# Layer-1 router logits: two alternating PSUM accumulators, with the Vector engine's read moved one step later

A Trainium2 kernel in raw Bass, reviewed for correctness before it was run.

## The reference

~~~python
import numpy as np
import jax
import jax.numpy as jnp
def _softmax(x, axis=-1):
    return jax.nn.softmax(x, axis=axis)
def _gelu(x):
    return jax.nn.gelu(x, approximate=True)
def _silu(x):
    return jax.nn.silu(x)
def _sigmoid(x):
    return jax.nn.sigmoid(x)
def _layernorm(x, axis=-1, eps=1e-05):
    m = jnp.mean(x, axis=axis, keepdims=True)
    v = jnp.var(x, axis=axis, keepdims=True)
    return (x - m) / jnp.sqrt(v + eps)
def _scatter_add(tgt, idx, src, axis=0):
    return tgt.at[idx].add(src)
def _segment_sum(src, seg, n):
    return jax.ops.segment_sum(src, seg, n)
kernel_name = 'mk_xattn_ffn_d2_seqx_r4_0787e5'
def setup_inputs(seed: int=0):
    np.random.seed(seed)
    _w = jnp.asarray
    def _rec_inputs():
        import jax
        import jax.numpy as jnp
        _rk = jax.random.key(seed)
        x = -0.0002928 + 1 * jax.random.normal(jax.random.fold_in(_rk, 1), (2, 1024, 256), jnp.float32)
        _lenS = 1024 - jax.random.randint(jax.random.fold_in(_rk, 7), (2,), 0, max(1, 1024 // 4) + 1, jnp.int32)
        _lenS2 = 77 - jax.random.randint(jax.random.fold_in(_rk, 8), (2,), 0, max(1, 77 // 4) + 1, jnp.int32)
        _ctx_1024P = jax.random.normal(jax.random.fold_in(_rk, 11), (2, 16, 256), jnp.float32)
        _ctx_1024c = jax.random.dirichlet(jax.random.fold_in(_rk, 511), 0.3 * jnp.ones((16,), jnp.float32), (2, 77))
        _ctx_1024t = jnp.einsum('bsk,bkd->bsd', _ctx_1024c, _ctx_1024P)
        _ctx_1024t = _ctx_1024t * jax.lax.rsqrt(jnp.mean(jnp.square(_ctx_1024t)) + 1e-12) * 0.953939
        ctx_1024 = -1.39393e-06 + 0.999914 * (_ctx_1024t + 0.3 * jax.random.normal(jax.random.fold_in(_rk, 611), (2, 77, 256), jnp.float32))
        return (x, ctx_1024)
    x, ctx_1024 = _rec_inputs()
    def _L0_xattn_setup():
        import jax, jax.numpy as jnp
        import numpy as np
        EPS = 1e-06
        def rmsnorm(x, scale):
            ms = jnp.mean(jnp.square(x), axis=-1, keepdims=True)
            return x * jax.lax.rsqrt(ms + EPS) * scale
        key = jax.random.key(seed)
        ks = jax.random.split(key, 8)
        B, Q, K, D, H, DH = (2, 512, 512, 256, 16, 64)
        s = 1.0 / np.sqrt(D)
        return {'inputs_q': jax.random.normal(ks[0], (B, Q, D), jnp.float32), 'inputs_kv': jax.random.normal(ks[1], (B, K, D), jnp.float32), 'Wq': jax.random.normal(ks[2], (D, H, DH), jnp.float32) * s, 'Wk': jax.random.normal(ks[3], (D, H, DH), jnp.float32) * s, 'Wv': jax.random.normal(ks[4], (D, H, DH), jnp.float32) * s, 'scale_q': jnp.ones((DH,), jnp.float32), 'scale_k': jnp.ones((DH,), jnp.float32), 'Wo': jax.random.normal(ks[5], (H, DH, D), jnp.float32) * (1.0 / np.sqrt(H * DH)), 'bo': jnp.zeros((D,), jnp.float32)}
    _L0_xattn_all = _L0_xattn_setup()
    _L0_xattn_in = {k: v for k, v in _L0_xattn_all.items() if k in ('Wq', 'Wk', 'Wv', 'scale_q', 'scale_k', 'Wo', 'bo')}
    del _L0_xattn_all
    def _L0_ffn_setup():
        import jax, jax.numpy as jnp
        import numpy as np
        D, H, E, K = (256, 256, 8, 2)
        def _moe(x, router_w, w_in, b_in, w_out, b_out):
            B, S, Dm = x.shape
            T = B * S
            x2 = x.reshape(T, Dm)
            logits = x2 @ router_w
            probs = jax.nn.softmax(logits, axis=-1)
            top_p, top_e = jax.lax.top_k(probs, K)
            flat_e = top_e.reshape(-1)
            flat_p = top_p.reshape(-1)
            tok = jnp.repeat(jnp.arange(T), K)
            order = jnp.argsort(flat_e)
            se, sp, st = (flat_e[order], flat_p[order], tok[order])
            xd = x2[st]
            N = xd.shape[0]
            h = jnp.zeros((N, H), x.dtype)
            for e in range(E):
                m = (se == e)[:, None]
                h = h + jnp.where(m, jax.nn.gelu(xd @ w_in[e] + b_in[e]), 0.0)
            y = jnp.zeros((N, Dm), x.dtype)
            for e in range(E):
                m = (se == e)[:, None]
                y = y + jnp.where(m, h @ w_out[e] + b_out[e], 0.0)
            y = y * sp[:, None]
            out = jnp.zeros((T, Dm), x.dtype).at[st].add(y)
            return out.reshape(B, S, Dm)
        key = jax.random.key(seed)
        ks = jax.random.split(key, 5)
        s = lambda k, shape, scale: jax.random.normal(k, shape, dtype=jnp.float32) * scale
        return {'input_batch': s(ks[0], (2, 128, D), 1.0), 'router_w': s(ks[1], (D, E), D ** (-0.5)), 'w_in': s(ks[2], (E, D, H), D ** (-0.5)), 'b_in': jnp.zeros((E, H), jnp.float32), 'w_out': s(ks[3], (E, H, D), H ** (-0.5)), 'b_out': jnp.zeros((E, D), jnp.float32)}
    _L0_ffn_all = _L0_ffn_setup()
    _L0_ffn_in = {k: v for k, v in _L0_ffn_all.items() if k in ('router_w', 'w_in', 'b_in', 'w_out', 'b_out')}
    del _L0_ffn_all
    def _L1_xattn_setup():
        import jax, jax.numpy as jnp
        import numpy as np
        D1, D2, D3 = (256, 256, 256)
        key = jax.random.key(seed)
        k1, k2, kw, kb = jax.random.split(key, 4)
        x1 = jax.random.normal(k1, (8, 512, D1), dtype=jnp.float32)
        x2 = jax.random.normal(k2, (8, 512, D2), dtype=jnp.float32)
        bound = 1.0 / np.sqrt(D1 + D2)
        W = jax.random.uniform(kw, (D3, D1 + D2), minval=-bound, maxval=bound, dtype=jnp.float32)
        b = jax.random.uniform(kb, (D3,), minval=-bound, maxval=bound, dtype=jnp.float32)
        return {'x1': x1, 'x2': x2, 'W': W, 'b': b}
    _L1_xattn_all = _L1_xattn_setup()
    _L1_xattn_in = {k: v for k, v in _L1_xattn_all.items() if k in ('W', 'b')}
    del _L1_xattn_all
    def _L1_ffn_setup():
        import jax, jax.numpy as jnp
        import numpy as np
        B, S, D, H, E, K = (4, 512, 256, 1024, 8, 2)
        key = jax.random.key(seed)
        ks = jax.random.split(key, 7)
        s_d = 1.0 / np.sqrt(D)
        s_h = 1.0 / np.sqrt(H)
        return {'x': jax.random.normal(ks[0], (B, S, D), dtype=jnp.float32), 'router_w': jax.random.uniform(ks[1], (E, D), jnp.float32, -s_d, s_d), 'router_b': jax.random.uniform(ks[2], (E,), jnp.float32, -s_d, s_d), 'w1': jax.random.uniform(ks[3], (E, H, D), jnp.float32, -s_d, s_d), 'b1': jax.random.uniform(ks[4], (E, H), jnp.float32, -s_d, s_d), 'w2': jax.random.uniform(ks[5], (E, D, H), jnp.float32, -s_h, s_h), 'b2': jax.random.uniform(ks[6], (E, D), jnp.float32, -s_h, s_h)}
    _L1_ffn_all = _L1_ffn_setup()
    _L1_ffn_in = {k: v for k, v in _L1_ffn_all.items() if k in ('router_w', 'router_b', 'w1', 'b1', 'w2', 'b2')}
    del _L1_ffn_all
    return {'x': x, 'ctx_1024': ctx_1024, 'L0_xattn_Wq': _L0_xattn_in['Wq'], 'L0_xattn_Wk': _L0_xattn_in['Wk'], 'L0_xattn_Wv': _L0_xattn_in['Wv'], 'L0_xattn_scale_q': _L0_xattn_in['scale_q'], 'L0_xattn_scale_k': _L0_xattn_in['scale_k'], 'L0_xattn_Wo': _L0_xattn_in['Wo'], 'L0_xattn_bo': _L0_xattn_in['bo'], 'L0_ffn_router_w': _L0_ffn_in['router_w'], 'L0_ffn_w_in': _L0_ffn_in['w_in'], 'L0_ffn_b_in': _L0_ffn_in['b_in'], 'L0_ffn_w_out': _L0_ffn_in['w_out'], 'L0_ffn_b_out': _L0_ffn_in['b_out'], 'L1_xattn_W': _L1_xattn_in['W'], 'L1_xattn_b': _L1_xattn_in['b'], 'L1_ffn_router_w': _L1_ffn_in['router_w'], 'L1_ffn_router_b': _L1_ffn_in['router_b'], 'L1_ffn_w1': _L1_ffn_in['w1'], 'L1_ffn_b1': _L1_ffn_in['b1'], 'L1_ffn_w2': _L1_ffn_in['w2'], 'L1_ffn_b2': _L1_ffn_in['b2']}
def reference(x, ctx_1024, L0_xattn_Wq, L0_xattn_Wk, L0_xattn_Wv, L0_xattn_scale_q, L0_xattn_scale_k, L0_xattn_Wo, L0_xattn_bo, L0_ffn_router_w, L0_ffn_w_in, L0_ffn_b_in, L0_ffn_w_out, L0_ffn_b_out, L1_xattn_W, L1_xattn_b, L1_ffn_router_w, L1_ffn_router_b, L1_ffn_w1, L1_ffn_b1, L1_ffn_w2, L1_ffn_b2):
    import jax
    import jax.numpy as jnp
    def _L0_xattn_ref(inputs_q, inputs_kv, Wq, Wk, Wv, scale_q, scale_k, Wo, bo):
        import jax, jax.numpy as jnp
        import numpy as np
        EPS = 1e-06
        def rmsnorm(x, scale):
            ms = jnp.mean(jnp.square(x), axis=-1, keepdims=True)
            return x * jax.lax.rsqrt(ms + EPS) * scale
        softmax_axis = -1
        q = jnp.einsum('bqd,dhe->bqhe', inputs_q, Wq)
        k = jnp.einsum('bkd,dhe->bkhe', inputs_kv, Wk)
        v = jnp.einsum('bkd,dhe->bkhe', inputs_kv, Wv)
        q = rmsnorm(q, scale_q)
        k = rmsnorm(k, scale_k)
        q = q / jnp.sqrt(jnp.asarray(q.shape[-1], q.dtype))
        attn = jnp.einsum('bqhe,bkhe->bhqk', q, k)
        attn = jax.nn.softmax(attn, axis=softmax_axis)
        x = jnp.einsum('bhqk,bkhe->bqhe', attn, v)
        out = jnp.einsum('bqhe,hed->bqd', x, Wo) + bo
        return out
    def _L0_ffn_ref(input_batch, router_w, w_in, b_in, w_out, b_out):
        import jax, jax.numpy as jnp
        import numpy as np
        D, H, E, K = (256, 256, 8, 2)
        def _moe(x, router_w, w_in, b_in, w_out, b_out):
            B, S, Dm = x.shape
            T = B * S
            x2 = x.reshape(T, Dm)
            logits = x2 @ router_w
            probs = jax.nn.softmax(logits, axis=-1)
            top_p, top_e = jax.lax.top_k(probs, K)
            flat_e = top_e.reshape(-1)
            flat_p = top_p.reshape(-1)
            tok = jnp.repeat(jnp.arange(T), K)
            order = jnp.argsort(flat_e)
            se, sp, st = (flat_e[order], flat_p[order], tok[order])
            xd = x2[st]
            N = xd.shape[0]
            h = jnp.zeros((N, H), x.dtype)
            for e in range(E):
                m = (se == e)[:, None]
                h = h + jnp.where(m, jax.nn.gelu(xd @ w_in[e] + b_in[e]), 0.0)
            y = jnp.zeros((N, Dm), x.dtype)
            for e in range(E):
                m = (se == e)[:, None]
                y = y + jnp.where(m, h @ w_out[e] + b_out[e], 0.0)
            y = y * sp[:, None]
            out = jnp.zeros((T, Dm), x.dtype).at[st].add(y)
            return out.reshape(B, S, Dm)
        return _moe(input_batch, router_w, w_in, b_in, w_out, b_out)
    def _L1_xattn_ref(x1, x2, W, b):
        import jax, jax.numpy as jnp
        import numpy as np
        D1, D2, D3 = (256, 256, 256)
        d1 = x1.shape[-1]
        W1 = W[:, :d1]
        W2 = W[:, d1:]
        part1 = jnp.einsum('bld,ed->ble', x1, W1)
        part2 = jnp.einsum('bld,ed->be', x2, W2) / x2.shape[1]
        return part1 + part2[:, None, :] + b
    def _L1_ffn_ref(x, router_w, router_b, w1, b1, w2, b2):
        import jax, jax.numpy as jnp
        import numpy as np
        B, S, D, H, E, K = (4, 512, 256, 1024, 8, 2)
        Bx, Sx, Dx = x.shape
        x_flat = x.reshape(-1, Dx)
        logits = x_flat @ router_w.T + router_b
        probs = jax.nn.softmax(logits, axis=-1)
        topk_prob, topk_idx = jax.lax.top_k(probs, K)
        y = jnp.zeros_like(x_flat)
        for e in range(E):
            gate = jnp.sum(jnp.where(topk_idx == e, topk_prob, 0.0), axis=-1)
            h = jax.nn.gelu(x_flat @ w1[e].T + b1[e])
            out = h @ w2[e].T + b2[e]
            y = y + gate[:, None] * out
        return y.reshape(Bx, Sx, Dx)
    x = x + _L0_xattn_ref(_layernorm(x, axis=-1), ctx_1024, L0_xattn_Wq, L0_xattn_Wk, L0_xattn_Wv, L0_xattn_scale_q, L0_xattn_scale_k, L0_xattn_Wo, L0_xattn_bo)
    x = x + _L0_ffn_ref(_layernorm(x, axis=-1), L0_ffn_router_w, L0_ffn_w_in, L0_ffn_b_in, L0_ffn_w_out, L0_ffn_b_out)
    x = x + _L1_xattn_ref(_layernorm(x, axis=-1), ctx_1024, L1_xattn_W, L1_xattn_b)
    x = x + _L1_ffn_ref(_layernorm(x, axis=-1), L1_ffn_router_w, L1_ffn_router_b, L1_ffn_w1, L1_ffn_b1, L1_ffn_w2, L1_ffn_b2)
    return x
_drawn_inputs = setup_inputs
def setup_inputs(seed=0):
    import zlib
    import numpy as np
    out = dict(_drawn_inputs(seed))
    spreads = {'L0_xattn_scale_q': (1.0, 0.2),
     'L0_xattn_scale_k': (1.0, 0.2),
     'L0_xattn_bo': (0.0, 0.1),
     'L0_ffn_b_in': (0.0, 0.304),
     'L0_ffn_b_out': (0.0, 0.1)}
    factors = {'L1_xattn_b': 2.947, 'L1_ffn_router_b': 6.667, 'L1_ffn_b1': 8.0, 'L1_ffn_b2': 8.0}
    for name, (base, spread) in spreads.items():
        noise = np.random.default_rng([zlib.crc32(name.encode()), seed]).standard_normal(out[name].shape)
        drawn = base * np.exp(spread * noise) if base else spread * noise
        out[name] = jnp.asarray(drawn.astype(out[name].dtype))
    for name, factor in factors.items():
        out[name] = (out[name] * factor).astype(out[name].dtype)
    return out
~~~

## The kernel before

This version passed the check below.

Parts that the change does not touch are left out, as marked.

~~~python
import math
from contextlib import ExitStack
import concourse.bass as bass
from concourse import mybir
F32, F16, I32, U32 = mybir.dt.float32, mybir.dt.float16, mybir.dt.int32, mybir.dt.uint32
ALU = mybir.AluOpType
ACT = mybir.ActivationFunctionType
AX = mybir.AxisListType
P = 128
RSQRT_SEED = 0x5F3759DF
def product(shape):
    r = 1
    for n in shape:
        r *= n
    return r
def carve(region, at, shape, dt):
    size = 2 if dt == F16 else 4
    end = at + product(shape) * size
    v = region[:, at // 4:(end + 3) // 4]
    if dt != F32:
        v = v.bitcast(dt)
    if len(shape) > 1:
# ... lines 23 to 25 left out
class LayerNorm:
    def __init__(self, n, sem, region, at, ps, D, tiles):
        self.n, self.ps = n, ps
        self.full32, at = carve(region, at, [2, D], F32)
        self.rows, at = carve(region, at, [2, 2 * D], F16)
        self.xT, at = carve(region, at, [2, 2 * D // P, P], F16)
        self.end = at
        self.var = sem(f"ln{n}_variance")
# ... lines 34 to 42 left out
def build(nc, x, ctx_t, wq, wk, wv, scale_q, scale_k, wo, bo, rw0, w_in0, b_in0, w_out0, b_out0,
          cw1_t, cw2_t, cb, rw1_t, rb1, w1_t, b1, w2_t, b2, out):
    T, D = x.shape
    DC = D // P
    NT = T // P
    NB = 2
    L = ctx_t.shape[1] // NB
    DH = scale_q.shape[0]
    HE = wq.shape[1]
    NH = HE // DH
    NP = NH // 2
    PW = 2 * L
    NS = NH * L
    KC = math.ceil(NS / P)
    E = rw0.shape[1]
    H0, H1 = w_in0.shape[2], w1_t.shape[2]
    A = 2
    SW = A * P
    NSLOT = (2 * T + E * (SW - 1)) // SW
    NQ = A * NSLOT
    WS = 64.0
    PS = 1024.0
    LN_EPS, RMS_EPS = 1e-5, 1e-6
    CH = 1024
    NEG = -3.0e38
    VW_FIRST = 12
    VW_STEP = 4
    AHEAD = 2
    RING = 4
    with ExitStack() as ctx:
        def sb(name, shape, dt):
            return ctx.enter_context(nc.sbuf_tensor(name, shape, dt))
        sems = {}
        def sem(name):
            if name not in sems:
                sems[name] = ctx.enter_context(nc.semaphore(name))
# ... lines 79 to 81 left out
        WBR = sb("wb_region", [P, 8192], F32)
        X = sb("x_res", [P, NT, D], F32)
        SLR = sb("slot_region", [P, 4096], F32)
        STG = sb("staging", [P, 2, CH], F32)
# ... lines 86 to 89 left out
        PSUM = ctx.enter_context(nc.psum_tensor("banks", [P, 8, 512], F32))
# ... lines 91 to 137 left out
        wc = sb("wc", [P, 2, DC, D], F16)
        rws = sb("rws", [P, 2, 2, DC, E], F16)
        rbb = sb("rbb", [P, E], F32)
        b_in0_s = sb("b_in0_s", [P, E * (H0 // P)], F32)
        b1_s = sb("b1_s", [P, E * (H1 // P)], F32)
# ... lines 143 to 149 left out
        rs = sb("rs", [P, NH], F32)
        lg = sb("lg", [P, NT, E], F32)
        gates = sb("gates", [P, 2, NT], F32)
        slots = sb("slots", [P, NT, 2], U32)
        index = sb("index", [P, NQ], U32)
        back = lg[:, :, :].rearrange("p t e -> p (t e)")[:, 0:NQ].bitcast(U32)
        expert = sb("expert", [P, 2, NSLOT], I32)
        rows_dram = nc.dram_tensor("normed_rows", [T, 2 * D], F16).ap()
        y_dram = nc.dram_tensor("sorted_y", [NQ * P, D], F32).ap()
        y_token = nc.dram_tensor("token_y", [2 * (T + 1) + NQ * P, D], F32).ap()
        chunks = []
        for dc in range(DC):
            chunks.append((wq[dc * P:(dc + 1) * P, :], wq_h[:, dc, :], wq_l[:, dc, :]))
        chunks.append((cw1_t.rearrange("(c p) n -> p c n", p=P), wc[:, 0, :, :], wc[:, 1, :, :]))
        chunks.append((None, rws[:, 0, :, :, :].rearrange("p a b c -> p (a b c)"),
                       rws[:, 1, :, :, :].rearrange("p a b c -> p (a b c)")))
        PRE = len(chunks)
        per = DC * H0
# ... lines 168 to 172 left out
        B_CH = len(chunks)
# ... lines 174 to 184 left out
        NCH = len(chunks)
        A_CH = 16
        LATE = 2 * (per // CH)
        def scaled(k):
            return k // 2 + 1 if k < NCH - LATE else (NCH - LATE) // 2 + k - (NCH - LATE) + 1
        def staged(k):
            hi = chunks[k][1]
# ... lines 192 to 196 left out
        for layer, (H, wa, wb, b_s) in enumerate(((H0, wb_in, wb_out, b_in0_s), (H1, w1s, w2s, b1_s))):
            m = Moe()
            m.H, m.HC, m.wa, m.wb, m.b = H, H // P, wa, wb, b_s
            m.PARTS = A if layer else 1
            m.HH = m.HC // m.PARTS
            m.LAG = 3 - m.PARTS
            m.rows, at = carve(SLR, 0, [RING, A, 2 * D], F16)
            m.xT, at = carve(SLR, at, [2, 2 * DC, SW], F16)
            m.y, at = carve(SLR, at, [2, A, D], F32)
            if layer == 0:
                m.g, at = carve(W1R, 65536 - 8192, [2, m.HH, SW], F32)
                m.hh, at = carve(W1R, at, [2, m.HC, SW], F16)
                m.hl, at = carve(W1R, at, [2, m.HC, SW], F16)
                m.b2, _ = carve(W2R, 65536 - 8192, [E * D], F32)
            else:
                m.hh, at = carve(WBR, 0, [2, m.HC, SW], F16)
                m.hl, at = carve(WBR, at, [2, m.HC, SW], F16)
                m.g, at = carve(WBR, at, [2, m.HH, SW], F32)
                assert at <= 24576
                m.b2, _ = carve(WBR, 24576, [E * D], F32)
            moes.append(m)
        NG_BUF = 3
        yg, at = carve(WBR, 0, [NG_BUF, 2, D], F32)
        ln2 = LayerNorm(2, sem, WBR, at, half(0, 0), D, NT)
        ln3 = LayerNorm(3, sem, WBR, ln2.end, half(1, 0), D, NT)
        onehot1, at = carve(SLR, 0, [2 * NT, P], F16)
        route1, at = carve(SLR, at, [1600], F32)
        assert ln3.end <= 24576 and at <= 16384
        yg1, _ = carve(WBR, 0, [6, 2, D], F32)
        behind = route1[:, 1040:1040 + NQ]
        routes = [route0, route1]
        onehots = [onehot0, onehot1]
        GP = 4
        groups = [(a, min(a + GP, KC)) for a in range(0, KC, GP)]
        NG = len(groups)
        score_banks = PSUM[:, 3:6, 0:6 * L].rearrange("p b (h k) -> p b h k", k=L)
        SSQ = bank[5][:, 320:320 + NH]
        LOG = bank[5][:, 400:400 + E]
        q_ps = PSUM[:, 1:3, :].rearrange("p b (j t) -> p (b j) t", t=P)
        o_ps = bank[0][:, 0:D]
        c_ps = [bank[6][:, 0:D], bank[7][:, 0:D]]
        FULL = NP // 3
        LAST = slice(FULL * 6, NH)
        def slot_columns(j):
            return bank[7 * (j % 2)].bitcast(F16)[:, 0:2 * DC * SW].rearrange("p (c t) -> p c t", t=SW)
        def slot_banks(j):
            b = 5 if A == 2 else 5 + j % 2
            return PSUM[:, b:b + A, 0:D]
        def hidden(m, u):
            b = 1 + 2 * (u % 2)
            return PSUM[:, b:b + 2, :].rearrange("p b (c t) -> p (b c) t", t=SW)[:, 0:m.HH, :]
        block = ctx.enter_context(nc.Block())
        @block.sync
        def _(sp):
            def load(dst, src, name):
                sp.dma_start(dst, src).then_inc(sem(name), 16)
            def stage(k):
                if k >= 2:
                    sp.wait_ge(sem(f"chunk_lo{k % 2}"), k // 2)
                loaded = sem(f"chunk_loaded{k % 2}")
                src = chunks[k][0]
                if src is None:
                    n = DC * E
                    for layer, w in enumerate((rw0, rw1_t)):
                        sp.dma_start(STG[:, k % 2, layer * n:(layer + 1) * n].rearrange("p (c e) -> p c e", c=DC),
                                     w.rearrange("(c p) e -> p c e", p=P)).then_inc(
                            loaded if layer else sem("router_loaded"), 16)
                    return
                dst = STG[:, k % 2, 0:product(src.shape[1:])]
                if len(src.shape) == 3:
                    dst = dst.rearrange("p (a b) -> p a b", a=src.shape[1])
                if len(src.shape) == 4:
                    dst = dst.rearrange("p (e a b) -> p e a b", e=src.shape[1], a=src.shape[2])
# ... lines 270 to 295 left out
            load(b1_s[:, :], b1, "b1_loaded")
            load(rbb[:, :], rb1.partition_broadcast(P), "rb_loaded")
            sp.wait_ge(sem("vw_done"), NB * KC)
            rows_v = rows_dram.rearrange("(t p) d -> t p d", p=P)
# ... lines 300 to 477 left out
        def _(act):
            s_ = nc.scalar
            def split_hi(k):
# ... lines 481 to 483 left out
                elif len(chunks[k][0].shape) == 4:
                    n = sum(1 for c in range(k % 2, k + 1, 2) if chunks[c][0] is not None and len(chunks[c][0].shape) == 4)
                    act.wait_ge(sem(f"chunk_part{k % 2}"), 16 * n)
                s_.activation(chunks[k][1], staged(k), ACT.Copy, scale=WS).then_inc(sem(f"chunk_hi{k % 2}"), 1)
                if k % 2 == 0 or k >= NCH - LATE:
                    act.wait_ge(sem(f"chunk_hi{k % 2}"), k // 2 + 1)
                    s_.activation(staged(k), staged(k), ACT.Copy, scale=WS).then_inc(sem("chunk_scaled"), 1)
            for j in range(NP):
                act.wait_ge(sem("k_done"), j + 1)
# ... lines 493 to 509 left out
            def vw_hi(n):
                act.wait_ge(sem("vw_done"), n + 1)
                if n >= 4:
                    act.wait_ge(sem("vw_ready"), n - 3)
                s_.activation(vwf[:, n % 4, :], bank[6 + n % 2][:, 0:D], ACT.Copy, scale=WS)
                s_.activation(vw[:, n // KC, n % KC, 0, :], bank[6 + n % 2][:, 0:D], ACT.Copy, scale=WS).then_inc(
                    sem("vw_hi"), 1)
            def norm(o, i):
# ... lines 518 to 530 left out
            def columns(o, i, user):
                act.wait_ge(o.tr, i + 1)
                if i >= 2:
                    act.wait_ge(sem(user), i - 1)
                s_.activation(o.xT[:, i % 2], o.ps, ACT.Copy).then_inc(o.cols, 1)
            def q_hi(i):
                act.wait_ge(sem("q_done"), i + 1)
# ... lines 538 to 540 left out
                if i >= 1:
                    act.wait_ge(sem("ssq_done"), i)
                s_.activation(qsq, q_ps, ACT.Square, scale=1.0 / WS).then_inc(sem("q_sq"), 1)
            def exp(i):
                act.wait_ge(sem("scores_scaled"), i + 1)
                v = pb[i % 3][:, 0:NS]
                s_.activation(v, v, ACT.Exp, scale=1.0 / (WS * WS)).then_inc(sem("exp_done"), 1)
            def pt_hi(i, n):
                a, b = groups[n]
# ... lines 550 to 636 left out
        def _(dve):
# ... lines 638 to 644 left out
            link(v.tensor_tensor(sks[:, 2:3], sks[:, 0:1], sks[:, 1:2], ALU.mult))
            link(v.tensor_scalar(sks[:, 3:4], sks[:, 2:3], WS / math.sqrt(DH), None, ALU.mult))
            dve.wait_ge(sem("ctx_loaded"), 16)
            link(v.tensor_reduce(cmean, ctx_s.rearrange("p c (b k) -> p c b k", b=NB), axis=AX.X, op=ALU.add))
# ... lines 649 to 668 left out
            for part in range(2):
                kp = kv[:, part * half_n:(part + 1) * half_n]
                link(v.tensor_scalar(y.bitcast(I32), kp.bitcast(I32), -0.5, float(RSQRT_SEED), ALU.mult, ALU.add))
                for n in range(3):
                    link(v.tensor_tensor(t, y, y, ALU.mult))
                    link(v.scalar_tensor_tensor(out=t, in0=t, scalar=-0.5, in1=kp, op0=ALU.mult, op1=ALU.mult))
                    link(v.scalar_tensor_tensor(out=y if n < 2 else kp, in0=t, scalar=1.5, in1=y, op0=ALU.add,
                                                op1=ALU.mult))
            v.scalar_tensor_tensor(out=pb[0][:, 0:NS], in0=pb[0][:, 0:NS], scalar=sks[:, 3:4], in1=kv,
                                   op0=ALU.mult, op1=ALU.mult).then_inc(sem("k_normed"), 1)
            for b in range(NB):
# ... lines 680 to 683 left out
                dve.wait_ge(sem("ctx_bias_ready"), b + 1)
                link(v.tensor_scalar(ctx_bias[:, b, 0, :], cb_s[:, b, :], WS, None, ALU.mult))
                link(v.scalar_tensor_tensor(out=ctx_bias[:, b, 1, :], in0=cb_s[:, b, :], scalar=WS,
                                            in1=ctx_bias[:, b, 0, :], op0=ALU.mult, op1=ALU.subtract))
            def k_lo():
# ... lines 689 to 693 left out
            def split_lo(k):
                dve.wait_ge(sem("chunk_hi1"), k // 2 + 1)
                v.scalar_tensor_tensor(out=chunks[k][2], in0=staged(k), scalar=WS, in1=chunks[k][1],
                                       op0=ALU.mult, op1=ALU.subtract).then_inc(sem("chunk_lo1"), 1)
            def norm_lo(o, i):
# ... lines 699 to 714 left out
                if i == 0:
                    dve.wait_ge(sem("kb_ready"), 2)
                if i >= 3:
                    dve.wait_ge(sem("weights_tr"), NG * (i - 2))
                row = pb[i % 3][:, 0:NS].rearrange("p (h k) -> p h k", k=L)
                v.tensor_tensor(row[:, 0:FULL * 6, :].rearrange("p (b h) k -> p b h k", b=FULL), full,
                                mxs[:, 0:FULL * 6].rearrange("p (b h) -> p b h", b=FULL)[:, :, :, None].to_broadcast(
                                    [P, FULL, 6, L]), ALU.subtract)
                v.tensor_tensor(row[:, LAST, :], last, mxs[:, LAST][:, :, None].to_broadcast([P, NH - FULL * 6, L]),
                                ALU.subtract).then_inc(sem("scores_shifted"), 1)
            def sums(i):
                dve.wait_ge(sem("exp_done"), i + 1)
                if i >= 1:
                    dve.wait_ge(sem("weights_ready"), i)
                link(v.tensor_reduce(rs[:, :], pb[i % 3][:, 0:NS].rearrange("p (h k) -> p h k", k=L), axis=AX.X,
                                     op=ALU.add))
                link(v.reciprocal(rs[:, :], rs[:, :]))
                v.tensor_scalar(rs[:, :], rs[:, :], PS, None, ALU.mult).then_inc(sem("row_sums"), 1)
            def pt_lo(i, n):
                a, b = groups[n]
                dve.wait_ge(sem("pt_hi"), NG * i + n + 1)
                v.tensor_tensor(ptl[:, a:b, :], bank[6 + (NG * i + n) % 2][:, 0:(b - a) * P].rearrange(
                    "p (c t) -> p c t", t=P), pth[:, a:b, :], ALU.subtract).then_inc(sem("pt_lo"), 1)
            def q_lo(i):
                dve.wait_ge(sem("q_sq"), i + 1)
                v.tensor_tensor(ql, q_ps, qh, ALU.subtract).then_inc(sem("q_lo"), 1)
            def add_attn(i):
                dve.wait_ge(sem("attn_done"), i + 1)
                dve.wait_ge(ln0.full, i + 1)
                v.scalar_tensor_tensor(out=X[:, i, :], in0=o_ps, scalar=1.0 / (WS * PS), in1=X[:, i, :],
                                       op0=ALU.mult, op1=ALU.add).then_inc(sem("attn_added"), 1)
                dve.wait_ge(sem("attn_added"), i + 1)
            def logits(layer, i):
                dve.wait_ge(sem(f"logits_done{layer}"), i + 1)
                if layer == 0:
                    v.tensor_scalar(lg[:, i, :], LOG, 1.0 / WS, None, ALU.mult).then_inc(sem("logits_read0"), 1)
                else:
                    if i == 0:
                        dve.wait_ge(sem("rb_loaded"), 16)
                    v.scalar_tensor_tensor(out=lg[:, i, :], in0=LOG, scalar=1.0 / WS, in1=rbb[:, :],
                                           op0=ALU.mult, op1=ALU.add).then_inc(sem("logits_read1"), 1)
            for s in range(NT + 9):
                if 0 <= s - 6 < NT:
                    add_attn(s - 6)
                if 0 <= s - 2 < NT:
                    q_lo(s - 2)
                if 1 <= s < NT:
                    if s % (NT // 4) == 0:
                        dve.wait_ge(sem(f"x_loaded{s // (NT // 4)}"), 16)
                    stats(ln0, s)
                if 0 <= s - 6 < NT:
                    stats(ln1, s - 6)
                if 0 <= s - 5 < NT:
                    pt_lo(s - 5, 0)
                    pt_lo(s - 5, 1)
                if 0 <= s - 4 < NT:
                    sums(s - 4)
                if 0 <= s - 5 < NT:
                    pt_lo(s - 5, 2)
                if 0 <= s - 2 < NT:
                    q_ms(s - 2)
                if 0 <= s - 8 < NT:
                    logits(0, s - 8)
                if 0 <= s - 2 < NT:
                    shift(s - 2)
                if s == 0:
                    split_lo(1)
                if s < NT:
                    norm_lo(ln0, s)
                if 0 <= s - 6 < NT:
                    norm_lo(ln1, s - 6)
                if s == 0:
                    k_lo()
                if s == 3:
                    split_lo(3)
                if 0 <= s - 6 < NT and (PRE + s - 6) % 2:
                    split_lo(PRE + s - 6)
            def route(layer):
# ... lines 793 to 802 left out
                counts = r[:, 1216:1216 + 64]
                dve.wait_ge(sem(f"logits_read{layer}"), NT)
                if layer == 0:
                    dve.wait_ge(sem("consts_ready"), 1)
                cur = lg[:, :, :]
                f8 = first8[:, None, :].to_broadcast([P, NT, E])
                for c, m in enumerate((m1, m2)):
# ... lines 810 to 818 left out
                v.tensor_tensor(hot, oh[0], oh[1], ALU.add).then_inc(sem("hot"), 1)
                link(v.tensor_tensor(te(ex), lg[:, :, :], m1[:, :, None].to_broadcast([P, NT, E]), ALU.subtract))
                v.tensor_tensor(m2, m2, m1, ALU.subtract).then_inc(sem("route_shift"), 1)
                dve.wait_ge(sem("counts_done"), layer + 1)
# ... lines 823 to 886 left out
            def slot_cols(layer, j):
                m = moes[layer]
                dve.wait_ge(sem(f"slot_tr{layer}"), j + 1)
                if j >= 2:
                    dve.wait_ge(sem(f"slot_h{layer}"), m.PARTS * (j - 1))
                v.tensor_copy(m.xT[:, j % 2], slot_columns(j)).then_inc(
                    sem(f"slot_cols{layer}"), 1)
            def slot_bias(layer, j, a):
# ... lines 895 to 901 left out
                bias = m.b[:, bass.ds(expert_of[j] * m.HC + a * m.HH, m.HH)]
                v.scalar_tensor_tensor(out=m.g[:, u % 2], in0=hidden(m, u), scalar=1.0 / WS,
                                       in1=bias[:, :, None].to_broadcast([P, m.HH, SW]),
                                       op0=ALU.mult, op1=ALU.add).then_inc(sem(f"h_biased{layer}"), 1)
# ... lines 906 to 912 left out
            def slot_out(layer, j):
                m = moes[layer]
                dve.wait_ge(sem(f"slot_y{layer}"), j + 1)
                if j >= 2:
                    dve.wait_ge(sem(f"y_kept{layer}_{j % 2}"), 16 * (A if layer else 1) * (j // 2))
                b2 = m.b2[:, bass.ds(expert_of[j] * D, D)]
                v.scalar_tensor_tensor(out=m.y[:, j % 2], in0=slot_banks(j), scalar=1.0 / WS,
                                       in1=b2[:, None, :].to_broadcast([P, A, D]),
                                       op0=ALU.mult, op1=ALU.add).then_inc(sem(f"y_ready{layer}"), 1)
            expert_of = {}
            def slots_of(layer):
                dve.wait_ge(sem("b_in0_loaded" if layer == 0 else "b1_loaded"), 16)
                dve.wait_ge(sem(f"b2_loaded{layer}"), 16)
                m = moes[layer]
                for s in range(NSLOT + m.LAG + 2):
                    if 0 <= s - m.LAG - 2 < NSLOT:
                        slot_out(layer, s - m.LAG - 2)
                    if s < NSLOT:
                        slot_cols(layer, s)
                    for a in range(m.PARTS):
                        if 0 <= s - 1 < NSLOT:
                            slot_bias(layer, s - 1, a)
                    for a in range(m.PARTS):
                        if 0 <= s - m.LAG < NSLOT:
                            slot_lo(layer, s - m.LAG, a)
                    k = PRE + A_CH + s
                    if layer == 0 and k < NCH - LATE and k % 2:
                        split_lo(k)
            def combine(layer, i, ring):
                n = ring.shape[1]
                dve.wait_ge(sem(f"y_gathered{layer}_{i % n}"), 32 * (i // n + 1))
                for c in range(2):
                    if c:
                        dve.wait_ge(sem(f"y_used{layer}"), 2 * i + 1)
                    v.scalar_tensor_tensor(out=X[:, i, :], in0=ring[:, i % n, c, :], scalar=gates[:, c, i:i + 1],
                                           in1=X[:, i, :], op0=ALU.mult, op1=ALU.add).then_inc(sem(f"y_used{layer}"), 1)
                dve.wait_ge(sem(f"y_used{layer}"), 2 * i + 2)
            def add_linear(i):
                dve.wait_ge(ln2.full, i + 1)
                dve.wait_ge(sem("linear_done"), i + 1)
                v.scalar_tensor_tensor(out=X[:, i, :], in0=c_ps[i % 2], scalar=1.0 / WS, in1=X[:, i, :],
                                       op0=ALU.mult, op1=ALU.add).then_inc(sem("linear_added"), 1)
            route(0)
            slots_of(0)
            def mark(ins):
                chain[0] += 1
                ins.then_inc(sem("dve_chain"), 1)
                return chain[0]
            for s in range(NT + 8):
                a, b = s - 2, s - 5
                if 0 <= a < NT:
                    dve.wait_ge(sem(f"y_gathered0_{a % NG_BUF}"), 32 * (a // NG_BUF + 1))
                    v.scalar_tensor_tensor(out=X[:, a, :], in0=yg[:, a % NG_BUF, 0, :], scalar=gates[:, 0, a:a + 1],
                                           in1=X[:, a, :], op0=ALU.mult, op1=ALU.add).then_inc(sem("y_used0"), 1)
                if 0 <= b < NT:
                    add_linear(b)
                if 0 <= a < NT:
                    dve.wait_ge(sem("y_used0"), 2 * a + 1)
                    v.scalar_tensor_tensor(out=X[:, a, :], in0=yg[:, a % NG_BUF, 1, :], scalar=gates[:, 1, a:a + 1],
                                           in1=X[:, a, :], op0=ALU.mult, op1=ALU.add).then_inc(sem("y_used0"), 1)
                if 0 <= b < NT:
                    dve.wait_ge(sem("linear_added"), b + 1)
                    stat_b = mark(v.bn_stats(st6[:, ln3.n, :], X[:, b, :]))
                if 0 <= a < NT:
                    dve.wait_ge(sem("y_used0"), 2 * a + 2)
                    stat_a = mark(v.bn_stats(st6[:, ln2.n, :], X[:, a, :]))
                if 0 <= b < NT:
                    if b >= 2:
                        dve.wait_ge(ln3.full, b - 1)
                    dve.wait_ge(sem("dve_chain"), stat_b)
                    stat_b = mark(v.bn_aggr(mv[:, ln3.n, b % 2, :], st6[:, ln3.n, :]))
                if 0 <= a < NT:
                    if a >= 2:
                        dve.wait_ge(ln2.full, a - 1)
                    dve.wait_ge(sem("dve_chain"), stat_a)
                    stat_a = mark(v.bn_aggr(mv[:, ln2.n, a % 2, :], st6[:, ln2.n, :]))
                if 0 <= b < NT:
                    dve.wait_ge(sem("dve_chain"), stat_b)
                    var = mv[:, ln3.n, b % 2, 1:2]
                    v.tensor_scalar_add(var, var, LN_EPS).then_inc(ln3.var, 1)
                if 0 <= a < NT:
                    dve.wait_ge(sem("dve_chain"), stat_a)
                    var = mv[:, ln2.n, a % 2, 1:2]
                    v.tensor_scalar_add(var, var, LN_EPS).then_inc(ln2.var, 1)
                if 0 <= s - 3 < NT:
                    norm_lo(ln2, s - 3)
                if 0 <= s - 6 < NT:
                    norm_lo(ln3, s - 6)
                if 0 <= s - 8 < NT:
                    logits(1, s - 8)
            route(1)
            slots_of(1)
            for i in range(NT):
                combine(1, i, yg1)
        @block.tensor
        def _(pe):
            t = nc.tensor
            def mm(o, a, b, start, stop):
                return t.matmul(o, a, b, start=start, stop=stop)
            def three(o, ah, al, bh, bl, first, last):
                mm(o, ah, bh, first, False)
                mm(o, ah, bl, False, False)
                return mm(o, al, bh, False, last)
            pe.wait_ge(sem("ctx_loaded"), 16)
            pe.wait_ge(sem("wk_loaded"), 16)
            pe.wait_ge(sem("heads_ready"), 1)
            for s in range(NP + 1):
                if s < NP:
                    if s >= 2:
                        pe.wait_ge(sem("k_copied"), s - 1)
                    for dc in range(DC):
                        last = mm(bank[3 + s % 2][:, 0:NB * L], wk_s[:, dc, s * P:(s + 1) * P], ctx_s[:, dc, :],
                                  dc == 0, dc == DC - 1)
                    last.then_inc(sem("k_done"), 1)
                if s >= 1:
                    pe.wait_ge(sem("k_sq"), s)
                    if s >= 2:
                        pe.wait_ge(sem("k_ms"), s - 1)
                    mm(bank[5][:, 0:NB * L], heads2, ksq[:, s - 1, :], True, True).then_inc(sem("k_ssq"), 1)
            pe.wait_ge(sem("wv_loaded"), 16)
            for j in range(NP):
                if j >= 2:
                    pe.wait_ge(sem("vt_copied"), 2 * (j - 1))
                for dc in range(DC):
                    last = mm(bank[1 + j % 2][:, 0:NB * L], wv_s[:, dc, j * P:(j + 1) * P], ctx_s[:, dc, :],
                              dc == 0, dc == DC - 1)
                last.then_inc(sem("vt_done"), 1)
            pe.wait_ge(sem("mean_ready"), 1)
            pe.wait_ge(sem("cw2_loaded"), 16)
            pe.wait_ge(sem("k_copied"), NP)
            for b in range(NB):
                for dc in range(DC):
                    last = mm(bank[3 + b][:, 0:D], cmb[:, dc, b, :], cw2[:, dc, :], dc == 0, dc == DC - 1)
                last.then_inc(sem("mean_done"), 1)
            pe.wait_ge(sem("wo_loaded"), 16)
# ... lines 1048 to 1069 left out
            def q_proj(i):
# ... lines 1071 to 1074 left out
                if i >= 1:
                    pe.wait_ge(sem("q_lo"), i)
                xT = ln0.xT[:, i % 2]
                for j in range(NP):
                    w = slice(j * P, (j + 1) * P)
                    for dc in range(DC):
                        last = three(q_ps[:, j, :], wq_h[:, dc, w], wq_l[:, dc, w], xT[:, dc, :], xT[:, DC + dc, :],
                                     dc == 0, dc == DC - 1)
                last.then_inc(sem("q_done"), 1)
            def scores(i):
# ... lines 1085 to 1090 left out
                if i >= 7:
                    pe.wait_ge(sem("logits_read0"), i - 6)
                b = i // (NT // NB)
                for j in range(NP):
                    kh = kbh[:, j, b].rearrange("p a k -> p (a k)")
                    kl = kbl[:, j, b].rearrange("p a k -> p (a k)")
                    last = three(bank[3 + j // 3][:, PW * (j % 3):PW * (j % 3 + 1)], qh[:, j, :], ql[:, j, :], kh, kl,
                                 True, True)
                last.then_inc(sem("scores_done"), 1)
            def q_squares(i):
                pe.wait_ge(sem("q_sq"), i + 1)
                for j in range(NP):
                    last = mm(SSQ[:, 2 * j:2 * j + 2], qsq[:, j, :], heads2[:, 0:DH + 1:DH], True, True)
                last.then_inc(sem("ssq_done"), 1)
            def weights_t(i, n):
                if n == 0:
                    pe.wait_ge(sem("weights_ready"), i + 1)
                if i == 0 and n == 0:
                    pe.wait_ge(sem("vw_ready"), NB * KC)
                if NG * i + n >= 2:
                    pe.wait_ge(sem("pt_lo"), NG * i + n - 1)
                a, b = groups[n]
                for c in range(a, b):
                    last = t.transpose(bank[6 + (NG * i + n) % 2][:, (c - a) * P:(c - a + 1) * P],
                                       pb[i % 3][:, c * P:(c + 1) * P], ident_f)
                last.then_inc(sem("weights_tr"), 1)
            def attn(i):
                pe.wait_ge(sem("pt_lo"), NG * (i + 1))
                pe.wait_ge(ln0.cols, min(NT, i + 5))
                if i >= 2:
                    pe.wait_ge(ln1.cols, i - 1)
                if i >= 1:
                    pe.wait_ge(sem("attn_added"), i)
                b = i // (NT // NB)
                for c in range(KC):
                    last = three(o_ps, pth[:, c, :], ptl[:, c, :], vw[:, b, c, 0, :], vw[:, b, c, 1, :],
                                 c == 0, c == KC - 1)
                last.then_inc(sem("attn_done"), 1)
            def logits(layer, o, i):
                pe.wait_ge(o.cols, i + 1)
                if i == 0:
                    pe.wait_ge(sem("chunk_lo0"), PRE // 2)
                    pe.wait_ge(sem("chunk_lo1"), PRE // 2)
                if i >= 1:
                    pe.wait_ge(sem(f"logits_read{layer}"), i)
                if layer == 0:
                    pe.wait_ge(sem("scores_shifted"), min(NT, i + 6))
                for dc in range(DC):
                    last = three(LOG, o.xT[:, i % 2, dc, :], o.xT[:, i % 2, DC + dc, :], rws[:, 0, layer, dc, :],
                                 rws[:, 1, layer, dc, :], dc == 0, dc == DC - 1)
                last.then_inc(sem(f"logits_done{layer}"), 1)
            for n in range(VW_FIRST):
                v_wo(n)
            for s in range(NT + 9):
                if 0 <= s - 5 < NT:
                    weights_t(s - 5, 0)
                    weights_t(s - 5, 1)
                if 0 <= s - 1 < NT:
                    if s - 1 >= 5:
                        pe.wait_ge(sem("attn_added"), s - 5)
                    if s - 1 >= 7:
                        pe.wait_ge(ln1.cols, s - 7)
                    transposed(ln0, s - 1)
                if 0 <= s - 7 < NT:
                    pe.wait_ge(sem("attn_added"), min(NT, s - 5))
                    if s - 1 >= NT:
                        pe.wait_ge(ln0.cols, NT)
                    transposed(ln1, s - 7)
                if 0 <= s - 2 < NT:
                    scores(s - 2)
                if 0 <= s - 5 < NT:
                    weights_t(s - 5, 2)
                if 0 <= s - 2 < NT:
                    q_squares(s - 2)
                if 0 <= s - 8 < NT:
                    logits(0, ln1, s - 8)
                for n in range(VW_FIRST + VW_STEP * s, min(NB * KC, VW_FIRST + VW_STEP * (s + 1))):
                    v_wo(n)
                if 0 <= s - 1 < NT:
                    q_proj(s - 1)
                if 0 <= s - 5 < NT:
                    attn(s - 5)
            def route(layer):
                r = routes[layer]
# ... lines 1175 to 1199 left out
            def slot_up(layer, j):
# ... lines 1201 to 1203 left out
                pe.wait_ge(sem(f"slot_cols{layer}"), j + 1)
                xT = m.xT[:, j % 2]
                for a in range(m.PARTS):
                    u = m.PARTS * j + a
# ... lines 1208 to 1210 left out
                    for hc in range(m.HH):
                        for dc in range(DC):
                            o = dc * m.H + (a * m.HH + hc) * P
                            last = three(ps[:, hc, :], m.wa[:, bass.ds(e + o, P)], m.wa[:, bass.ds(e + (per + o), P)],
                                         xT[:, dc, :], xT[:, DC + dc, :], dc == 0, dc == DC - 1)
                    last.then_inc(sem(f"slot_h{layer}"), 1)
            def slot_down(layer, j):
# ... lines 1218 to 1223 left out
                for hc in range(m.HC):
                    wh = m.wb[:, bass.ds(e + hc * D, D)]
                    wl = m.wb[:, bass.ds(e + (per + hc * D), D)]
                    for a in range(A):
                        c = slice(a * P, (a + 1) * P)
                        last = three(slot_banks(j)[:, a, :], m.hh[:, j % 2, hc, c], m.hl[:, j % 2, hc, c], wh, wl,
                                     hc == 0, hc == m.HC - 1)
                last.then_inc(sem(f"slot_y{layer}"), 1)
            def slots_of(layer):
                m = moes[layer]
                pe.wait_ge(sem("routed"), layer + 1)
                n = B_CH if layer == 0 else NCH
                pe.wait_ge(sem("chunk_lo0"), n // 2)
                pe.wait_ge(sem("chunk_lo1"), n // 2)
# ... lines 1238 to 1245 left out
            def linear(i):
                pe.wait_ge(ln2.cols, i + 1)
                if i >= 2:
                    pe.wait_ge(sem("linear_added"), i - 1)
                xT = ln2.xT[:, i % 2]
                for dc in range(DC):
                    three(c_ps[i % 2], xT[:, dc, :], xT[:, DC + dc, :], wc[:, 0, dc, :], wc[:, 1, dc, :], dc == 0, False)
                for n in range(2):
                    last = mm(c_ps[i % 2], ident_h[:, :], ctx_bias[:, i // (NT // NB), n, :], False, n == 1)
# ... lines 1255 to 1257 left out
            for s in range(NT + 8):
# ... lines 1259 to 1263 left out
                if 0 <= s - 7 < NT:
                    logits(1, ln3, s - 7)
            route(1)
            slots_of(1)
def kernel(**inputs):
# ... lines 1269 to 1272 left out
    D = a["x"].shape[-1]
    P_ = 128
    E = a["L0_ffn_b_in"].shape[0]
# ... lines 1276 to 1304 left out
    args = [nc.dram_tensor(k, v.shape, mybir.dt.from_np(v.dtype), kind="ExternalInput").ap() for k, v in arrays.items()]
    out = nc.dram_tensor("out", arrays["x"].shape, F32, kind="ExternalOutput").ap()
# ... lines 1307 to 1310 left out
~~~

## The change

The layer-1 router product gets two PSUM homes, `LOG1`, in banks 4 and 5, chosen by token tile parity. The Tensor engine can then start a tile's logits while the previous tile's are still unread. The Vector engine reads each result one pipeline step later, so it no longer stalls on a product issued just before. Layer 0 keeps its single place in bank 5, because the attention scores fill bank 4 there.

~~~diff
--- before.py
+++ after.py
@@ -230,9 +230,10 @@
         groups = [(a, min(a + GP, KC)) for a in range(0, KC, GP)]
         NG = len(groups)
         score_banks = PSUM[:, 3:6, 0:6 * L].rearrange("p b (h k) -> p b h k", k=L)
         SSQ = bank[5][:, 320:320 + NH]
-        LOG = bank[5][:, 400:400 + E]
+        LOG = [bank[5][:, 400:400 + E]] * 2
+        LOG1 = [bank[4][:, 400:400 + E], bank[5][:, 400:400 + E]]
         q_ps = PSUM[:, 1:3, :].rearrange("p b (j t) -> p (b j) t", t=P)
         o_ps = bank[0][:, 0:D]
         c_ps = [bank[6][:, 0:D], bank[7][:, 0:D]]
         FULL = NP // 3
@@ -746,13 +747,13 @@
                 dve.wait_ge(sem("attn_added"), i + 1)
             def logits(layer, i):
                 dve.wait_ge(sem(f"logits_done{layer}"), i + 1)
                 if layer == 0:
-                    v.tensor_scalar(lg[:, i, :], LOG, 1.0 / WS, None, ALU.mult).then_inc(sem("logits_read0"), 1)
+                    v.tensor_scalar(lg[:, i, :], LOG[i % 2], 1.0 / WS, None, ALU.mult).then_inc(sem("logits_read0"), 1)
                 else:
                     if i == 0:
                         dve.wait_ge(sem("rb_loaded"), 16)
-                    v.scalar_tensor_tensor(out=lg[:, i, :], in0=LOG, scalar=1.0 / WS, in1=rbb[:, :],
+                    v.scalar_tensor_tensor(out=lg[:, i, :], in0=LOG1[i % 2], scalar=1.0 / WS, in1=rbb[:, :],
                                            op0=ALU.mult, op1=ALU.add).then_inc(sem("logits_read1"), 1)
             for s in range(NT + 9):
                 if 0 <= s - 6 < NT:
                     add_attn(s - 6)
@@ -957,9 +958,9 @@
             def mark(ins):
                 chain[0] += 1
                 ins.then_inc(sem("dve_chain"), 1)
                 return chain[0]
-            for s in range(NT + 8):
+            for s in range(NT + 9):
                 a, b = s - 2, s - 5
                 if 0 <= a < NT:
                     dve.wait_ge(sem(f"y_gathered0_{a % NG_BUF}"), 32 * (a // NG_BUF + 1))
                     v.scalar_tensor_tensor(out=X[:, a, :], in0=yg[:, a % NG_BUF, 0, :], scalar=gates[:, 0, a:a + 1],
@@ -997,10 +998,10 @@
                 if 0 <= s - 3 < NT:
                     norm_lo(ln2, s - 3)
                 if 0 <= s - 6 < NT:
                     norm_lo(ln3, s - 6)
-                if 0 <= s - 8 < NT:
-                    logits(1, s - 8)
+                if 0 <= s - 9 < NT:
+                    logits(1, s - 9)
             route(1)
             slots_of(1)
             for i in range(NT):
                 combine(1, i, yg1)
@@ -1130,14 +1131,14 @@
                 pe.wait_ge(o.cols, i + 1)
                 if i == 0:
                     pe.wait_ge(sem("chunk_lo0"), PRE // 2)
                     pe.wait_ge(sem("chunk_lo1"), PRE // 2)
-                if i >= 1:
-                    pe.wait_ge(sem(f"logits_read{layer}"), i)
+                if i >= 1 + layer:
+                    pe.wait_ge(sem(f"logits_read{layer}"), i - layer)
                 if layer == 0:
                     pe.wait_ge(sem("scores_shifted"), min(NT, i + 6))
                 for dc in range(DC):
-                    last = three(LOG, o.xT[:, i % 2, dc, :], o.xT[:, i % 2, DC + dc, :], rws[:, 0, layer, dc, :],
+                    last = three((LOG1 if layer else LOG)[i % 2], o.xT[:, i % 2, dc, :], o.xT[:, i % 2, DC + dc, :], rws[:, 0, layer, dc, :],
                                  rws[:, 1, layer, dc, :], dc == 0, dc == DC - 1)
                 last.then_inc(sem(f"logits_done{layer}"), 1)
             for n in range(VW_FIRST):
                 v_wo(n)
~~~

## The check

The check is the build for the chip, then a run in the instruction-level simulator with its race detector on. The run must end, and the outputs must be finite and agree with the reference within bounds. The ways it can end:

A. it passes
B. a data race: two accesses to the same memory (SBUF, PSUM or DRAM) that nothing orders, a PSUM bank conflict among them
C. a semaphore race: a wait that different increments can meet, or an increment or clear that is not ordered with a wait and can change what the wait sees
D. deadlock or hang: instructions wait on each other for ever, whether the build finds the cycle, the simulator stops, or the run times out
E. NaN or inf turns up in an output or on the way
F. wrong values: finite, but they differ from the reference by more than the check allows
G. a read of memory that was never written or still holds another tile's data, or an access out of bounds
H. the build refuses the kernel: no space, an operand or instruction that the hardware rules do not allow, or a check of the builder such as low-precision accumulation
I. the chip stops the program with an error

## The review, before the run

Numbers used: T = 2048, so NT = 16. E = 8, L = 77, NSLOT = 23.

**Reuse of the two accumulators.** The Tensor engine writes `LOG1[i % 2]` and the Vector engine reads it in `logits(1, i)`. Tile i overwrites tile i-2, so it needs reads 0..i-2 finished, a count of i-1.
- The new wait is `if i >= 1 + layer: pe.wait_ge(sem(f"logits_read{layer}"), i - layer)`. For layer 1 and i = 2 it asks for 1, which is read 0. For i = 15 it asks for 14, which covers read 13. This is exact.
- For layer 0 the expression reduces to the old `i >= 1`, count i. Both entries of `LOG` are the same view, so layer 0 is unchanged.
- While tile i-1 is read, tile i goes to the other bank. The Trainium skill's PSUM page makes the bank and 32-partition quadrant the unit of collision; the alternation satisfies that.

**First use of each bank.** Tiles 0 and 1 have no read wait.
- Bank 5 was last read by layer 0's `slot_out`, through `slot_banks` (banks 5 and 6). Those reads precede `norm_lo(ln3, ...)` in Vector program order. The result passes through the transposes and ACT `columns` to `pe.wait_ge(o.cols, i + 1)`.
- Bank 4 held scores during attention. Columns 400:408 lie inside the 462 score columns there, so layer 0 could not use it, but layer 1 starts after attention.
- Layer 0's `hidden` has HH = 2 and SW = 256, so it fills one bank, 1 or 3, and never bank 4.

**Other users during this loop.** `c_ps` is in banks 6 and 7. `ln2` and `ln3` use `half(0, 0)` and `half(1, 0)`; the attention waits tie this family to bank 0, and nothing points to bank 4. The `start` flag on each logits group clears accumulate bits across the whole bank (same skill page), but no other group is open in bank 4 or 5.

**After the loop.** Layer 1's `hidden` does use banks 3 and 4. Vector `route(1)` first waits for `logits_read1` to reach NT, and only then produces `hot` and the data behind `routed`. Tensor `slots_of(1)` waits on `routed`. The Tensor side of `route` is not shown; it should need the one-hot rows before its first product.

**Deadlock.** Tensor step s runs `logits(1, s-7)` and needs count s-8, whose last increment is Vector `logits(1, s-9)` at the end of Vector step s. The old version also depended on the end of Vector step s. The Vector read now needs Tensor step s-2 instead of s-1. The cross-engine waits shown are no tighter than those that passed. An ACT `columns` call gated on `logits_read1` would be tighter, but the natural gate for `xT` is `logits_done1`, since the Tensor engine reads that buffer.

**Counts.** The Vector loop is now `range(NT + 9)`, so s-9 reaches 15 at s = 24: sixteen reads and sixteen increments. The other guarded bodies are empty in the extra trip. The Tensor loop of NT + 8 already covers s-7 = 15. Each of the two semaphores has one incrementing engine, in order, so running ahead by one cannot satisfy a wait falsely.

**Proxy ordering.** `logits_done1 >= k` now implies k-2 reads rather than k-1. Shown buffers have their own waits: `ln3.full` for `mv`, `linear_added` for `c_ps`, `y_used0` for `yg`. The later write of `lg` only moves away from layer 0's use of `lg`.

**Build and numerics.** Shapes, dtypes, scale and bias are unchanged; the same products are summed in the same order. `LOG` is now a list and both visible uses index it; a hidden bare use would fail at build.

Least trust: the unseen Tensor `route`, as the next possible writer of bank 4, and the unseen ACT `columns` gate for `ln3`.

A 92%, B 3%, C 1%, D 2%, E 0.3%, F 0.7%, G 0.3%, H 0.5%, I 0.2%

Forecast: A

## The result

The version passed the check.

## Why

The riskiest place is the reuse of the two accumulators. Tile i writes `LOG1[i % 2]`, last used by tile i-2, so the Vector engine must have finished read i-2. That is a count of i-1 on `logits_read1`. The changed lines `if i >= 1 + layer:` and `pe.wait_ge(sem(f"logits_read{layer}"), i - layer)` give exactly that: tile 2 waits for 1, tile 15 waits for 14. A wait one lower would let the Tensor engine overwrite a result that is still being read.

The overlap now allowed is read i-1 beside write i. These fall in different banks, because `LOG1` takes one view from bank 4 and one from bank 5. Two column ranges of a single bank would not do. The Trainium skill's PSUM page says that two engines on one bank and quadrant collide even at disjoint columns.

Of the two layers' logits phases, only layer 1's can use the home in bank 4. In attention, three products of `PW` = 154 columns fill columns 0 to 461 of bank 4, which covers 400 to 407. The change keeps layer 0 on `[bank[5][:, 400:400 + E]] * 2`, and with `layer` = 0 the wait is the old one. Giving layer 0 the alternating list would have put the even tiles' logits among the scores.

The first two tiles have no read wait, and they need the banks to be idle. Layer 0's `hidden` covers 2 × 256 columns, one bank, starting at bank 1 or 3, so it leaves bank 4 alone. Bank 5 was read by layer 0's `slot_out`. That comes before `norm_lo(ln3, ...)` in Vector order, and the logits wait on `o.cols`, which by data flow lies behind that normalisation (the bodies of `norm_lo` and `transposed` are left out).

After the loop, layer 1's `hidden` covers 4 × 256 columns and does reach bank 4. `route(1)` on the Vector engine executes `dve.wait_ge(sem(f"logits_read{layer}"), NT)` before the line that signals `hot`, so every read is over before the routing results that the slot products wait for through `routed`.

The trip counts agree. The Vector loop became `range(NT + 9)` together with `logits(1, s - 9)`, so s = 24 reads tile 15. Had the bound stayed at `NT + 8`, only 15 reads would be issued. The wait for `NT` in `route(1)` stands after the loop on that same engine, and the only increments shown come from those reads, so it could never be met (not run).

The later read makes no new cycle in the waits shown. Tensor step s runs tile s-7 and needs read s-9, issued in Vector step s. The old form needed read s-8, also issued in Vector step s. The Vector read now needs the product of Tensor step s-2, where it needed step s-1 before.

The numbers are untouched: the same six products per tile are summed in the same order, with the same scale and bias.

The pass does not say which left-out line does the ordering in three places: the Tensor side of `route`, the bank behind `half(1, 0)`, and the semaphore that gates `columns` for `ln3`. It shows that the whole ran to its end with no race found and with outputs within bounds. No time is shown, so whether the change is faster is not settled.

## On a chip

A simulator pass leaves open a run on the chip at real engine speeds, where the bank 4 and bank 5 overlap must be held apart by these same waits; no chip run is shown. The PSUM skill page says that a collision there ends the run with an error status and can return wrong data. The code's waits order the shown accesses by bank, so nothing in the text points to such a collision.

## The review in hindsight

The review was right. The deciding step was the count: tile i must follow read i-2, that is a count of i-1, and `i - layer` gives it "exact". It then checked that the overlapping read and write lie in different banks, that bank 4 is occupied in attention but not by layer 0's `hidden`, and that s = 24 yields the sixteenth read which `route(1)` waits for.

One step was weaker than it reads: "the attention waits tie this family to bank 0, and nothing points to bank 4". Those waits concern `ln0` and `ln1`. The views used here are `half(0, 0)` and `half(1, 0)`, and the definition of `half` is left out. The absence of a hint was taken as support, and the place was not listed among those deserving least trust, though the unseen `route` and `columns` were. The pass is consistent with the conclusion but does not show the bank.

## What to carry to other kernels

When one accumulator becomes two that alternate, a reuse wait that was exact may come down by one and no further; check it at the first and last trip, and check what else the old wait ordered. Put the two in different PSUM banks, not different columns, since collisions go by bank and quadrant. List every other user of the added bank before, during and after the loop, in each phase that shares the code. When a consumer moves a step later, lengthen its loop by one and check that the final count still meets the waits after it.
